# A change to a kernel

A Trainium2 kernel in raw Bass for eight cores. Each change is traced through the code before it is run; then its result is given, and at the end why.

## The inputs

From the reference program:

~~~python
kernel_name = 'mk_vit_tower_d1_tok_img4096_r4_a9e5e8'
~~~

The reference program's inputs, by name, type and shape, before any split over the cores:

~~~text
x: float32 [32, 64, 64, 2]
L0_tok_A_abslog: float32 [64, 64]
L0_tok_A_phase: float32 [64, 64]
L0_attn_Wq: float32 [1024, 4096]
L0_attn_Wk: float32 [1024, 1024]
L0_attn_Wv: float32 [1024, 1024]
L0_attn_Wo: float32 [4096, 1024]
L0_ffn_gate_w: float32 [8, 1024]
L0_ffn_base_w: float32 [1024, 1024]
L0_ffn_base_b: float32 [1024]
L0_ffn_lora_A: float32 [8, 16, 1024]
L0_ffn_lora_B: float32 [8, 1024, 16]
~~~

## The kernel

This version passes the check below. Parts that the changes do not touch are left out, as marked.

~~~python
from contextlib import ExitStack
import numpy as np
import concourse.bass as bass
from concourse import mybir
F32 = mybir.dt.float32
F16 = mybir.dt.float16
BF16 = mybir.dt.bfloat16
ALU = mybir.AluOpType
ACT = mybir.ActivationFunctionType
X = mybir.AxisListType.X
CORES = 8
P = 128
BATCH, POS, NST = 32, 64, 64
SEQS = BATCH // CORES
HID = 1024
HALF = HID // 2
TOK = SEQS * POS
TILES = TOK // P
KC = HID // P
HEADS, KVH, DH = 32, 8, 128
GRP = HEADS // KVH
H2 = GRP // 2
QW, KVW = GRP * DH, 2 * DH
GW = QW + KVW
STEPS = KVH * TILES
NE, RANK = 8, 16
ER = NE * RANK
AGW = ER + NE
PARTS = (F16, BF16)
SCORE = 1.0 / float(np.sqrt(DH))
LORA_SCALE = 2.0
EPS = 1e-5
BIG = 1e30
COARSE = 16
FINE = HID // COARSE
HH = P // NST
HJ = POS // HH
CHUNK = 8
CHUNKS = HJ // CHUNK
MC = COARSE + 1
MAGIC = 12582912.0
PI = float(np.pi)
PAIRS = KC // 2
AUX = ["ag"] + [("base", c) for c in range(KC)] + ["lb"]
AUX_PER_GROUP = 2
PIECES, GROUP_END, AUX_END = [], [], {}
for g in range(KVH):
    PIECES += [("w", g, i) for i in range(PAIRS)]
    GROUP_END.append(len(PIECES))
# ... lines 50 to 53 left out
STAGE = 4
SLOT = 2 * GW
WO_N = HEADS // 2
WO_RING = 6
WO_LAG = 4
WO_EARLY = 3
def wo_slot(m):
    return m % WO_EARLY if m < 3 * WO_EARLY else m % (2 * WO_EARLY)
def wo_before(m):
    return max((x for x in range(m) if wo_slot(x) == wo_slot(m)), default=None)
WO_AHEAD = 4
WO_TAIL = {(0, "kvB"): [(0, 0), (0, 1)], (0, "t"): [(1, 0)], (0, "pt"): [(1, 1)], (0, "s"): [(2, 0), (2, 1)],
           (1, "v1"): [(3, 0)], (1, "pt"): [(3, 1)]}
WO_ORDER = []
for x in range(WO_AHEAD, WO_N + WO_LAG):
    WO_ORDER += [(1, x - WO_LAG)] + ([(0, x)] if x < WO_N else [])
def constants():
    p = np.arange(P)
    pos = p % POS
    inv = (1.0 / (np.float32(10000.0) ** (2.0 * np.arange(DH // 2, dtype=np.float32) / np.float32(DH)))).astype(np.float32)
    fr = pos[:, None].astype(np.float32) * inv[None, :]
    causal = pos[:, None] >= np.arange(POS)[None, :]
    s, t = p[:, None], p[None, :]
    mid = POS // 2 - 1
    cum = ((s % POS <= t % POS) * 1.0 - (s % POS <= mid) * 1.0) * (s // POS == t // POS) / 16.0
    mult = [FINE * a for a in range(COARSE)] + [1] + list(range(FINE))
    return {
        "ident": np.eye(P, dtype=np.float32),
        "rope": (np.sqrt(SCORE) * np.concatenate([np.cos(fr), np.sin(fr), -np.sin(fr)], axis=1)).astype(np.float32),
        "masks": np.concatenate([np.where(causal, 0.0, -BIG), (pos[:, None] <= np.arange(POS)[None, :]) * 1.0], axis=1).astype(np.float32),
        "cum": cum.astype(np.float32),
        "mult": np.broadcast_to(np.array(mult, np.float32), (P, len(mult))).copy(),
        "before": np.broadcast_to((np.arange(NE)[None, :] < np.arange(NE)[:, None]).astype(np.float32).reshape(1, NE * NE), (P, NE * NE)).copy(),
    }
class Names:
    pass
class Region:
    def __init__(self, tensor, words):
        self.tensor, self.words, self.used = tensor, words, 0
    def take(self, *shape, dt=F32):
        n = int(np.prod(shape))
        w = n if dt == F32 else n // 2
        assert self.used + w <= self.words, (self.used, w, self.words)
        flat = self.tensor[:, self.used:self.used + w]
        self.used += w
        if dt != F32:
            flat = flat.bitcast(dt)
        names = "abcde"[:len(shape)]
        return flat.rearrange(f"p ({' '.join(names)}) -> p {' '.join(names)}", **dict(zip(names, shape)))
def positive(eng, sem, value):
    if value > 0:
        eng.wait_ge(sem, value)
def tokens_stage(nc, io, m):
    sem = m.sem
# ... lines 108 to 112 left out
    h_done = sem("h_done")
    m.h_copied = [sem(f"h_copied{hh}") for hh in range(HH)]
    A = Region(m.work, m.work_words)
    params, cs = A.take(2, HJ), A.take(2, HJ, SEQS)
# ... lines 117 to 122 left out
    B = Region(m.base, m.base_words)
    gre, gim = (B.take(HJ, SEQS, COARSE) for _ in range(2))
    q1, q2, q3, q4 = (B.take(CHUNK, SEQS, COARSE) for _ in range(4))
    own = lambda hh: slice(hh * NST, (hh + 1) * NST)
# ... lines 127 to 135 left out
    def multipliers(act):
        act.dma_start(mult, io["mult"]).then_inc(mult_in, 16)
    def sync(sp):
        sp.dma_start(params.rearrange("p a j -> p (a j)"), io["params"]).then_inc(params_in, 16)
        sp.dma_start(cs.rearrange("p r j c -> p (r j c)"), io["x"]).then_inc(c_in, 16)
    def decays(pool):
        pool.wait_ge(params_in, 16)
        pool.wait_ge(mult_in, 16)
        nc.gpsimd.tensor_tensor(d1, by_coarse(la), mc, ALU.mult).then_inc(dec_arg, 1)
        for q in range(CHUNKS):
            nc.gpsimd.tensor_tensor(d2[:, chunk(q), :], by_fine(la, q), mf, ALU.mult).then_inc(dec_arg, 1)
    def powers(pool):
        pool.wait_ge(dec_done, 1)
        pool.wait_ge(coarse_trig, 1)
        nc.gpsimd.tensor_tensor(pim, s1[:, :, 0:COARSE], d1[:, :, 0:COARSE], ALU.mult).then_inc(coarse_done, 1)
        nc.gpsimd.tensor_tensor(pre, c1[:, :, 0:COARSE], d1[:, :, 0:COARSE], ALU.mult).then_inc(coarse_done, 1)
    def factors(pool, q):
        pool.wait_ge(coeffs, 1)
        pool.wait_ge(coarse_done, 2)
        positive(pool, g_im, q)
        nc.gpsimd.tensor_tensor(q3, outer(0, q), inner(pim, q), ALU.mult)
        nc.gpsimd.tensor_tensor(q4, outer(1, q), inner(pre, q), ALU.mult).then_inc(g_pool, 1)
        pool.wait_ge(fine_trig, q + 1)
        pool.wait_ge(dec_done, q + 2)
        nc.gpsimd.tensor_tensor(s2[:, chunk(q), :], s2[:, chunk(q), :], d2[:, chunk(q), :], ALU.mult).then_inc(fine_im, 1)
# ... lines 161 to 174 left out
    def decay_coarse(act):
        act.wait_ge(dec_arg, 1)
        nc.scalar.activation(d1, d1, ACT.Exp).then_inc(dec_done, 1)
    def decay_fine(act):
        for q in range(CHUNKS):
            act.wait_ge(dec_arg, q + 2)
            nc.scalar.activation(d2[:, chunk(q), :], d2[:, chunk(q), :], ACT.Exp).then_inc(dec_done, 1)
    def trig_coarse(act):
        a = nc.scalar.activation
        act.wait_ge(coarse_turns, 1)
        a(c1, t1, ACT.Abs).then_inc(mags, 1)
        a(s1, t1, ACT.Sin, scale=-2 * PI)
        act.wait_ge(mags, 1)
        a(c1, c1, ACT.Sin, bias=m.halfpi[:], scale=-2 * PI).then_inc(coarse_trig, 1)
    def trig_fine(act, q):
        a = nc.scalar.activation
        act.wait_ge(fine_turns, q + 1)
        a(c2[:, chunk(q), :], t2[:, chunk(q), :], ACT.Abs).then_inc(mags, 1)
        a(s2[:, chunk(q), :], t2[:, chunk(q), :], ACT.Sin, scale=-2 * PI)
        act.wait_ge(mags, q + 2)
        a(c2[:, chunk(q), :], c2[:, chunk(q), :], ACT.Sin, bias=m.halfpi[:], scale=-2 * PI).then_inc(fine_trig, 1)
    def copied(q, hh):
        return m.hT[own(hh)].rearrange("p a (c j) -> p j c a", c=SEQS)[:, chunk(q)], pH[hh][q]
    def copy(act, q, hh):
        act.wait_ge(h_done, q + 1)
        dst, src = copied(q, hh)
        nc.scalar.activation(dst, src, ACT.Copy).then_inc(m.h_copied[hh], 1)
    def copy_dve(dve, q, hh):
        dve.wait_ge(h_done, q + 1)
        dst, src = copied(q, hh)
        nc.vector.tensor_copy(dst, src).then_inc(m.h_copied[hh], 1)
    def vector(dve):
        v = nc.vector
        count = [0]
        def done(ins):
            count[0] += 1
            ins.then_inc(link, 1)
            return count[0]
        def after(c):
            dve.wait_ge(link, c)
        def reduced(t, k, angle, by, signal):
            after(done(v.tensor_tensor(t, angle, by, ALU.mult)))
            after(done(v.tensor_scalar(k, t, MAGIC, None, ALU.add)))
            f = lambda x: x.rearrange("p j n -> p (j n)")
            v.scalar_tensor_tensor(f(t), f(k), MAGIC, f(t), ALU.subtract, ALU.subtract).then_inc(signal, 1)
        def fine(q):
            reduced(t2[:, chunk(q), :], c2[:, chunk(q), :], by_fine(u, q), mf, fine_turns)
        def fine_real(q):
            dve.wait_ge(fine_trig, q + 1)
            dve.wait_ge(dec_done, q + 2)
            v.tensor_tensor(c2[:, chunk(q), :], c2[:, chunk(q), :], d2[:, chunk(q), :], ALU.mult).then_inc(fine_re, 1)
        def factor(q):
            positive(dve, g_re, q)
            v.tensor_tensor(q1, outer(0, q), inner(pre, q), ALU.mult)
            after(done(v.tensor_tensor(q2, outer(1, q), inner(pim, q), ALU.mult)))
            v.tensor_tensor(gre[:, chunk(q)], q1, q2, ALU.subtract).then_inc(g_re, 1)
            fine_real(q)
            dve.wait_ge(g_pool, q + 1)
            f = lambda x: x.rearrange("p j c a -> p (j c a)")
            v.scalar_tensor_tensor(f(gim[:, chunk(q)]), f(q3), -1.0, f(q4), ALU.mult, ALU.subtract).then_inc(g_im, 1)
# ... lines 235 to 281 left out
def norm_stage(nc, io, m):
    sem = m.sem
# ... lines 284 to 288 left out
    TURNS = COARSE // 4
    B = Region(m.base, m.base_words)
# ... lines 291 to 295 left out
    R = [m.bank[4 + i] for i in range(4)]
    pX = [[m.bank[2 * t + j][:].rearrange("p (c n) -> p c n", c=4) for j in range(2)] for t in range(TILES)]
    half = lambda j: slice(j * HALF, (j + 1) * HALF)
    def rows(pe):
        for hh in range(HH):
            pe.wait_ge(m.h_copied[hh], CHUNKS)
        for a in range(COARSE):
            last = nc.tensor.transpose(R[a // TURNS][:, (a % TURNS) * P:(a % TURNS + 1) * P], m.hT[:, a, :], m.ident[:])
            if a % TURNS == TURNS - 1:
                last.then_inc(rows_done, 1)
    def kept(t, i):
        n = TURNS * FINE
        return (m.ht[:, t, i * n:(i + 1) * n].rearrange("p (a b) -> p a b", a=TURNS),
                R[i][:].rearrange("p (a x b) -> p x a b", a=TURNS, x=HH)[:, t])
    def keep(act, t, i):
        act.wait_ge(rows_done, i + 1)
        dst, src = kept(t, i)
        nc.scalar.activation(dst, src, ACT.Copy).then_inc(kept_rows[t], 1)
    def moments(dve, t, i):
        n = TURNS * FINE
        dve.wait_ge(kept_rows[t], i + 1)
        nc.vector.bn_stats(st[:, t, i, :], m.ht[:, t, i * n:(i + 1) * n]).then_inc(stats, 1)
    def variances(dve):
        v = nc.vector
        dve.wait_ge(stats, TILES * COARSE // TURNS)
        for t in range(TILES):
            v.memset(carry[:, t:t + 1], 0.0)
            last = v.bn_aggr(mv[:, t, :], st[:, t])
        last.then_inc(var_ready, 1)
    def root(act):
        act.wait_ge(var_ready, 1)
        nc.scalar.activation(sd[:], mv[:, :, 1:2], ACT.Sqrt, bias=m.eps[:]).then_inc(sd_ready, 1)
    def normalise(dve):
        v = nc.vector
        dve.wait_ge(sd_ready, 1)
        v.reciprocal(rs[:], sd[:]).then_inc(rs_ready, 1)
        dve.wait_ge(rs_ready, 1)
        dve.wait_ge(var_ready, 1)
        v.scalar_tensor_tensor(shift[:], mv[:, 1, 0:1], -1.0, rs[:, 1, :], ALU.mult, ALU.mult).then_inc(shift_ready, 1)
        for j in range(2):
            v.tensor_scalar(xn[:, 0, half(j)], m.ht[:, 0, half(j)], mv[:, 0, 0:1], rs[:, 0, :], ALU.subtract, ALU.mult).then_inc(xn_ready[0], 1)
    def normalise_act(act):
        act.wait_ge(shift_ready, 1)
        for j in range(2):
            nc.scalar.activation(xn[:, 1, half(j)], m.ht[:, 1, half(j)], ACT.Identity, bias=shift[:], scale=rs[:, 1, :]).then_inc(xn_ready[1], 1)
    def transposes(pe):
        for j in range(2):
            for t in range(TILES):
                pe.wait_ge(xn_ready[t], j + 1)
                for c in range(4 * j, 4 * j + 4):
                    last = nc.tensor.transpose(pX[t][j][:, c % 4, :], xn[:, t, c * P:(c + 1) * P], m.ident[:])
                last.then_inc(x_t, 1)
    def columns(x, t, j):
        return x[:, 4 * j:4 * j + 4, :].rearrange("p k (c x j) -> p x k c j", c=SEQS, x=HH)[:, t]
    def features(t, j):
        return pX[t][j].rearrange("p k (c j) -> p k c j", c=SEQS)
    def high(act, j):
        for t in range(TILES):
            act.wait_ge(x_t, TILES * j + t + 1)
            nc.scalar.activation(columns(m.xh, t, j), features(t, j), ACT.Copy).then_inc(x_hi, 1)
    def low(dve, j):
        for t in range(TILES):
            dve.wait_ge(x_hi, TILES * j + t + 1)
            nc.vector.tensor_tensor(columns(m.xl, t, j), features(t, j), columns(m.xh, t, j), ALU.subtract).then_inc(x_lo, 1)
# ... lines 360 to 362 left out
def weights_stage(nc, io, m):
    sem = m.sem
# ... lines 365 to 381 left out
    def split(eng, count):
        positive(eng, w_first, min(count, PAIRS))
        positive(eng, w_ready, count - PAIRS)
    def load(eng, k):
        staged, _, src = parts(k)
        split(eng, k - STAGE + 1)
        eng.dma_start(staged, src).then_inc(w_in[k % STAGE], 16)
    def high(act, k):
        staged, dst, _ = parts(k)
        act.wait_ge(w_in[k % STAGE], 16 * (k // STAGE + 1))
        if PIECES[k][0] == "w":
            positive(act, m.q_done, (PIECES[k][1] - 1) * TILES)
        nc.scalar.activation(dst[0], staged, ACT.Copy).then_inc(w_high, 1)
    def low_pool(pool, k):
        staged, dst, _ = parts(k)
        pool.wait_ge(w_high, k + 1)
        nc.gpsimd.tensor_tensor(dst[1], staged, dst[0], ALU.subtract).then_inc(w_first, 1)
    def low(dve, k):
        staged, dst, _ = parts(k)
        dve.wait_ge(w_high, k + 1)
        nc.vector.tensor_tensor(dst[1], staged, dst[0], ALU.subtract).then_inc(w_ready, 1)
    m.weights_split = split
    return dict(load=load, high=high, low=low, low_pool=low_pool)
def wo_weights_stage(nc, io, m):
    sem = m.sem
    wo_in = [sem(f"wo_in{i}") for i in range(2 * WO_EARLY)]
    wo_high, wo_low = sem("wo_high"), sem("wo_low")
    m.wo_used = sem("wo_used")
    N = 2 * HID
    D = Region(m.work, m.work_words)
# ... lines 412 to 418 left out
    def low_done(eng, x):
        eng.wait_ge(wo_low, x + 1)
    def load(eng, x):
        slot, before = wo_slot(x), wo_before(x)
        if before is not None:
            low_done(eng, before)
        elif slot < WO_EARLY:
            m.weights_split(eng, len(PIECES))
        else:
            eng.wait_ge(m.o_copied, STEPS)
        turn = sum(wo_slot(y) == slot for y in range(x))
        eng.dma_start(slots[slot].rearrange("p (i n) -> p i n", i=2), io["wo"][x]).then_inc(wo_in[slot], 16)
    def high(act, x):
        slot = wo_slot(x)
        act.wait_ge(wo_in[slot], 16 * sum(wo_slot(y) == slot for y in range(x + 1)))
        if x < WO_RING:
            act.wait_ge(m.q_done, STEPS - TILES if x < per else STEPS)
        else:
            act.wait_ge(m.wo_used, x - WO_RING + 1)
        nc.scalar.activation(m.WoS[x % WO_RING][0], slots[slot], ACT.Copy).then_inc(wo_high, 1)
    def low(dve, x):
        slot, part = wo_slot(x), m.WoS[x % WO_RING]
        dve.wait_ge(wo_high, x + 1)
        nc.vector.tensor_tensor(part[1], slots[slot], part[0], ALU.subtract).then_inc(wo_low, 1)
    return dict(load=load, high=high, low=low, low_done=low_done)
def attention_stage(nc, io, m):
    sem, bank = m.sem, m.bank
    ident, rope, masks, cum, xh, xl = m.ident, m.rope, m.masks, m.cum, m.xh, m.xl
    W = Region(m.work, m.work_words)
    KV = W.take(2, TILES, KVW)
    K, V = KV[:, :, :, 0:DH], KV[:, :, :, DH:KVW]
    kx, gate, Ek, eGn = (W.take(TILES, DH) for _ in range(4))
    eG, KR, KD = (W.take(2, TILES, DH) for _ in range(3))
    kt1, kt2 = (W.take(TILES, 2, DH // 2) for _ in range(2))
    qnb, qsum, qrs = (W.take(2, GRP) for _ in range(3))
    knb, ksum, krs = (W.take(TILES) for _ in range(3))
    snb, ssum, srs = (W.take(2, 4) for _ in range(3))
    E, QR, QD = (W.take(2, GRP, DH) for _ in range(3))
    t1, t2 = (W.take(GRP, 2, DH // 2) for _ in range(2))
    QT, ET = W.take(2, 2, GRP, POS, dt=F16), W.take(2, GRP, POS)
    KRT, KDT = W.take(2, P, dt=F16), W.take(P)
    Lm, Es, PR = (W.take(2, 4, POS) for _ in range(3))
    PT = W.take(2, H2 * P)
    QP, KVP = bank[0:2], bank[2][:].rearrange("p (t d) -> p t d", t=TILES)
    TQ, TE = (bank[i][:].rearrange("p (h d) -> p h d", h=GRP) for i in (3, 4))
    KG = bank[5][:].rearrange("p (i d) -> p i d", i=4)
    G, KRP, KDP = KG[:, 0:TILES, :], KG[:, TILES, :], KG[:, TILES + 1, :]
    SC, PTP = bank[6][:, 0:4 * POS].rearrange("p (j t) -> p j t", j=4), bank[6][:, 0:H2 * P]
    LT = bank[6][:, 4 * POS:].rearrange("p (h t) -> p h t", h=GRP)
    OP = bank[7][:].rearrange("p (b h t) -> p b h t", b=2, h=GRP)
    own = lambda b: slice(b * POS, (b + 1) * POS)
    kv_done, kv_copied, q_done = sem("kv_done"), sem("kv_copied"), sem("q_done")
    qmax_ready, q_read, qexp_done, q_roped, qrs_ready, q_decayed = (sem(n) for n in
        ("qmax_ready", "q_read", "qexp_done", "q_roped", "qrs_ready", "q_decayed"))
    kmax_ready, kexp_done, k_terms, k_roped, krs_ready, k_decayed = (sem(n) for n in
        ("kmax_ready", "kexp_done", "k_terms", "k_roped", "krs_ready", "k_decayed"))
    kabs_done, knegexp_done, kln_done, gate_ready, G_done, eG_done = (sem(n) for n in
        ("kabs_done", "knegexp_done", "kln_done", "gate_ready", "G_done", "eG_done"))
    t_done, kt_done, qt_copied, kt_high, kt_copied, qt_low = (sem(n) for n in
        ("t_done", "kt_done", "qt_copied", "kt_high", "kt_copied", "qt_low"))
    sc_done, smax_ready, sexp_done, srs_ready, p_ready = (sem(n) for n in
        ("sc_done", "smax_ready", "sexp_done", "srs_ready", "p_ready"))
    pt_done, pt_copied, o_half, o_done, o_copied = (sem(n) for n in ("pt_done", "pt_copied", "o_half", "o_done", "o_copied"))
    mask_ready = sem("mask_ready")
    m.kv_copied, m.q_done, m.o_copied, m.q_read, m.qexp_done, m.qt_copied, m.qt_low = (
        kv_copied, q_done, o_copied, q_read, qexp_done, qt_copied, qt_low)
    m.kt_copied, m.pt_copied = kt_copied, pt_copied
    def run(even, odd, fns, beside):
        for n in range(STEPS + 3):
            for name, lag in (odd if n % 2 else even):
                if lag is None:
                    if n // TILES < KVH:
                        fns[name](n // TILES)
                elif 0 <= n - lag < STEPS:
                    fns[name](n - lag, (n - lag) % 2)
                beside(n, name)
    def constants_low(pool):
        pool.wait_ge(m.ident_in, 16)
        nc.gpsimd.tensor_copy(m.identb[:], ident[:]).then_inc(mask_ready, 1)
        pool.wait_ge(m.consts_in, 48)
        nc.gpsimd.tensor_copy(m.maskb[:], masks[:, 0, :]).then_inc(mask_ready, 1)
    def tensor(pe, beside):
        mm = nc.tensor.matmul
        def project(out, g, t, cols, chunks):
            tok = slice(t * P, (t + 1) * P)
            for c in chunks:
                wv = [m.Wg[g % 2][i][:, c, cols] for i in range(2)]
                mm(out, xh[:, c, tok], wv[0], start=(c == 0), stop=False, skip_group_check=True)
                mm(out, xh[:, c, tok], wv[1], start=False, stop=False, skip_group_check=True)
                last = mm(out, xl[:, c, tok], wv[0], start=False, stop=(c == KC - 1), skip_group_check=True)
            return last
        def kv(g, t):
            positive(pe, kv_copied, g)
            for i in range(PAIRS):
                m.weights_split(pe, GROUP_END[g] - PAIRS + i + 1)
                if g == 0 and t == 0:
                    pe.wait_ge(m.x_split, TILES * (i // 2 + 1))
                last = project(KVP[:, t, :], g, t, slice(QW, GW), range(2 * i, 2 * i + 2))
            last.then_inc(kv_done, 1)
        def kv_second(g):
            if g == 0:
                kv(0, 0)
            kv(g, 1)
        def kv_first(g):
            if g + 1 < KVH:
                kv(g + 1, 0)
        def transposes(n, p):
            g, t = n // TILES, n % TILES
            pe.wait_ge(q_roped, n + 1)
            pe.wait_ge(q_decayed, n + 1)
            pe.wait_ge(k_roped, g + 1)
            pe.wait_ge(k_decayed, g + 1)
            positive(pe, qt_copied, 2 * n)
            positive(pe, kt_copied, n)
            positive(pe, qt_low, n)
            nc.tensor.transpose(KRP, KR[:, g % 2, t, :], ident[:])
            nc.tensor.transpose(KDP, KD[:, g % 2, t, :], ident[:]).then_inc(kt_done, 1)
            for h in range(GRP):
                nc.tensor.transpose(TQ[:, h, :], QR[:, p, h, :], ident[:])
            for h in range(GRP):
                last = nc.tensor.transpose(TE[:, h, :], QD[:, p, h, :], ident[:])
            last.then_inc(t_done, 1)
        def q(n, p, chunks):
            return project(QP[p][:], n // TILES, n % TILES, slice(0, QW), chunks)
        def q_first(n, p):
            if n >= 2:
                pe.wait_ge(q_read, n - 1)
                pe.wait_ge(qexp_done, n - 1)
            q(n, p, range(KC // 2))
        def q_fifth(n, p):
            q(n, p, [KC // 2])
        def q_sixth(n, p):
            q(n, p, [KC // 2 + 1])
        def q_last(n, p):
            q(n, p, range(KC - 2, KC)).then_inc(q_done, 1)
        def cumulate(g):
            pe.wait_ge(gate_ready, g + 1)
            positive(pe, eG_done, g)
            positive(pe, kt_copied, TILES * g)
            mm(G.rearrange("p t d -> p (t d)"), cum[:], gate[:].rearrange("p t d -> p (t d)"), start=True, stop=True,
               skip_group_check=True).then_inc(G_done, 1)
        def scores(n, p):
            if n == 0:
                pe.wait_ge(mask_ready, 2)
            positive(pe, pt_copied, n)
            mm(SC, m.identb[:], m.maskb[:].unsqueeze(1).broadcast_to([P, 4, POS]), start=True, stop=False, skip_group_check=True)
            pe.wait_ge(qt_copied, 2 * (n + 1))
            pe.wait_ge(qt_low, n + 1)
            pe.wait_ge(kt_copied, n + 1)
            for hp in range(H2):
                for b in range(2):
                    rows = lambda x: QT[:, x, b, 2 * hp:2 * hp + 2, :].rearrange("p h t -> p (h t)")
                    for i, (x, y) in enumerate(((0, 0), (0, 1), (1, 0))):
                        mm(SC[:, 2 * hp + b, :], rows(x), KRT[:, y, own(b)], start=False, stop=(i == 2), skip_group_check=True)
            for b in range(2):
                last = mm(LT[own(b)].rearrange("p h t -> p (h t)"), KDT[:, own(b)], ET[:, b].rearrange("p h t -> p (h t)"),
                          start=True, stop=True, skip_group_check=True)
            last.then_inc(sc_done, 1)
        def p_transpose(n, p):
            pe.wait_ge(p_ready, n + 1)
            for hp in range(H2):
                last = nc.tensor.transpose(PTP[:, hp * P:(hp + 1) * P], PR[:, p, 2 * hp:2 * hp + 2, :].rearrange("p b t -> p (b t)"), ident[:])
            last.then_inc(pt_done, 1)
        def values(n, p, b, done):
            mm(OP[:, b].rearrange("p h t -> p (h t)"), V[own(b), (n // TILES) % 2, n % TILES, :], PT[own(b), p, :],
               start=True, stop=True, skip_group_check=True).then_inc(done, 1)
        def v_first(n, p):
            pe.wait_ge(pt_copied, n + 1)
            positive(pe, o_copied, n)
            values(n, p, 0, o_half)
        def v_second(n, p):
            pe.wait_ge(o_half, n + 1)
            values(n, p, 1, o_done)
        pe.wait_ge(m.consts_in, 48)
        run([("kvB", None), ("v1", 3), ("qa", 0), ("t", 1), ("q5", 0), ("pt", 2), ("q6", 0), ("qc", 0), ("s", 1), ("G", None), ("v0", 2)],
            [("v1", 3), ("qa", 0), ("q5", 0), ("q6", 0), ("qc", 0), ("t", 1), ("pt", 2), ("kvA", None), ("s", 1), ("v0", 2)],
            {"kvA": kv_first, "kvB": kv_second, "qa": q_first, "G": cumulate, "q5": q_fifth, "q6": q_sixth, "qc": q_last, "t": transposes,
             "s": scores, "pt": p_transpose, "v0": v_first, "v1": v_second}, beside)
    def scalar(act, beside):
        a = nc.scalar.activation
        def q_exp(n, p):
            act.wait_ge(q_done, n + 1)
            act.wait_ge(qmax_ready, n + 1)
            positive(act, q_decayed, n - 1)
            for h in range(GRP):
                last = a(E[:, p, h, :], QP[p][:, h * DH:(h + 1) * DH], ACT.Exp, bias=qnb[:, p, h:h + 1],
                         accum_out=qsum[:, p, h:h + 1])
            last.then_inc(qexp_done, 1)
        def s_exp(n, p):
            act.wait_ge(smax_ready, n + 1)
            positive(act, p_ready, n - 1)
            for j in range(4):
                last = a(Es[:, p, j, :], SC[:, j, :], ACT.Exp, bias=snb[:, p, j:j + 1], accum_out=ssum[:, p, j:j + 1])
            last.then_inc(sexp_done, 1)
        def kv_copy(g):
            act.wait_ge(kv_done, TILES * (g + 1))
            if g >= 2:
                act.wait_ge(k_roped, g - 1)
                act.wait_ge(gate_ready, g - 1)
                act.wait_ge(o_done, TILES * (g - 1))
            a(KV[:, g % 2], KVP, ACT.Copy).then_inc(kv_copied, 1)
        def gates(g):
            act.wait_ge(kv_copied, g + 1)
            positive(act, gate_ready, g)
            a(kx, K[:, g % 2], ACT.Abs).then_inc(kabs_done, 1)
            act.wait_ge(kabs_done, g + 1)
            a(kx, kx, ACT.Exp, scale=-1.0).then_inc(knegexp_done, 1)
            act.wait_ge(knegexp_done, g + 1)
            a(kx, kx, ACT.Ln, bias=1.0).then_inc(kln_done, 1)
        def k_exp(g):
            act.wait_ge(kmax_ready, g + 1)
            positive(act, k_decayed, g)
            for t in range(TILES):
                last = a(Ek[:, t, :], K[:, g % 2, t, :], ACT.Exp, bias=knb[:, t:t + 1], accum_out=ksum[:, t:t + 1])
            last.then_inc(kexp_done, 1)
        def t_copy(n, p):
            act.wait_ge(kt_done, n + 1)
            positive(act, sc_done, n)
            a(KRT[:, 0, :], KRP, ACT.Copy)
            a(KDT, KDP, ACT.Copy).then_inc(kt_high, 1)
            act.wait_ge(t_done, n + 1)
            for src, dst in ((TQ, QT[:, 0]), (TE, ET[:])):
                a(dst.rearrange("p b h t -> p h b t"), src[:].rearrange("p h (b t) -> p h b t", b=2), ACT.Copy).then_inc(qt_copied, 1)
        def decays(g):
            act.wait_ge(G_done, g + 1)
            positive(act, q_decayed, TILES * (g - 1))
            positive(act, k_decayed, g)
            a(eG[:, g % 2], G, ACT.Exp)
            a(eGn, G, ACT.Exp, scale=-1.0).then_inc(eG_done, 1)
        def o_copy(n, p):
            act.wait_ge(o_done, n + 1)
            g, t = n // TILES, n % TILES
            for x in range(HH):
                dst = m.oT[:, x, g * GRP:(g + 1) * GRP, 2 * t * HJ:2 * (t + 1) * HJ].rearrange("p h (b j) -> p b h j", b=2)
                last = a(dst, OP[:, :, :, x * HJ:(x + 1) * HJ], ACT.Copy, scale=0.5)
            last.then_inc(o_copied, 1)
        run([("qe", 1), ("se", 2), ("kvc", None), ("kg", None), ("o", 3), ("tc", 1), ("ke", None), ("d", None)],
            [("qe", 1), ("se", 2), ("o", 3), ("tc", 1)],
            {"kvc": kv_copy, "kg": gates, "ke": k_exp, "d": decays, "qe": q_exp, "tc": t_copy, "se": s_exp, "o": o_copy}, beside)
    def vector(dve, beside):
        v = nc.vector
        def rope_tab(table, dims):
            for _ in range(len(dims) - len(table.shape)):
                table = table.unsqueeze(1)
            return table.broadcast_to(dims)
        cos, sines = rope[:, 0, :], rope[:, 1:3, :]
        def q_max(n, p):
            dve.wait_ge(q_done, n + 1)
            positive(dve, qexp_done, n - 1)
            v.tensor_reduce(qnb[:, p, :], QP[p][:].rearrange("p (h d) -> p h d", h=GRP), X, ALU.max, negate=True).then_inc(qmax_ready, 1)
        def q_rope(n, p):
            q4 = QP[p][:].rearrange("p (h x d) -> p h x d", h=GRP, x=2)
            dims = [P, GRP, 2, DH // 2]
            dve.wait_ge(qexp_done, n + 1)
            positive(dve, q_roped, n)
            v.tensor_tensor(t1[:], q4, rope_tab(cos, dims), ALU.mult)
            v.tensor_tensor(t2[:, :, ::-1, :], q4, rope_tab(sines, dims), ALU.mult).then_inc(q_read, 1)
            dve.wait_ge(q_read, n + 1)
            positive(dve, t_done, n - 1)
            v.tensor_tensor(QR[:, p].rearrange("p h d -> p (h d)"), t1[:].rearrange("p h x d -> p (h x d)"),
                            t2[:].rearrange("p h x d -> p (h x d)"), ALU.add).then_inc(q_roped, 1)
        def q_decay(n, p):
            g, t = n // TILES, n % TILES
            dve.wait_ge(qexp_done, n + 1)
            dve.wait_ge(eG_done, g + 1)
            v.reciprocal(qrs[:, p, :], qsum[:, p, :]).then_inc(qrs_ready, 1)
            dve.wait_ge(qrs_ready, n + 1)
            positive(dve, t_done, n - 1)
            for h in range(GRP):
                last = v.scalar_tensor_tensor(QD[:, p, h, :], E[:, p, h, :], qrs[:, p, h:h + 1], eG[:, g % 2, t, :], ALU.mult, ALU.mult)
            last.then_inc(q_decayed, 1)
        def s_soft(n, p):
            dve.wait_ge(sc_done, n + 1)
            positive(dve, pt_copied, n - 1)
            v.scalar_tensor_tensor(Lm[:, p], LT, BIG, masks[:, 1, :].unsqueeze(1).broadcast_to([P, GRP, POS]), ALU.min, ALU.mult)
            positive(dve, sexp_done, n - 1)
            v.tensor_reduce(snb[:, p, :], SC, X, ALU.max, negate=True).then_inc(smax_ready, 1)
        def s_prob(n, p):
            dve.wait_ge(sexp_done, n + 1)
            v.reciprocal(srs[:, p, :], ssum[:, p, :]).then_inc(srs_ready, 1)
            dve.wait_ge(srs_ready, n + 1)
            positive(dve, pt_done, n - 1)
            v.tensor_tensor(PR[:, p], Es[:, p], srs[:, p, :].unsqueeze(2).broadcast_to([P, 4, POS]), ALU.mult).then_inc(p_ready, 1)
        def k_rope(g):
            Kg = K[:, g % 2]
            k4 = Kg.rearrange("p t (x d) -> p t x d", x=2)
            dims = [P, TILES, 2, DH // 2]
            dve.wait_ge(kv_copied, g + 1)
            positive(dve, kexp_done, g)
            v.tensor_reduce(knb, Kg, X, ALU.max, negate=True).then_inc(kmax_ready, 1)
            positive(dve, k_roped, g)
            v.tensor_tensor(kt1[:], k4, rope_tab(cos, dims), ALU.mult)
# ... lines 711 to 718 left out
        def k_tlow(n, p):
            dve.wait_ge(kt_high, n + 1)
            v.tensor_tensor(KRT[:, 1, :], KRP, KRT[:, 0, :], ALU.subtract).then_inc(kt_copied, 1)
        def q_tlow(n, p):
            dve.wait_ge(qt_copied, 2 * n + 1)
            v.tensor_tensor(QT[:, 1].rearrange("p b h t -> p h b t"), TQ[:].rearrange("p h (b t) -> p h b t", b=2),
                            QT[:, 0].rearrange("p b h t -> p h b t"), ALU.subtract).then_inc(qt_low, 1)
        def k_decay(g):
            dve.wait_ge(kexp_done, g + 1)
            dve.wait_ge(eG_done, g + 1)
            v.reciprocal(krs, ksum).then_inc(krs_ready, 1)
            dve.wait_ge(krs_ready, g + 1)
            positive(dve, t_done, TILES * (g - 1))
            for t in range(TILES):
                last = v.scalar_tensor_tensor(KD[:, g % 2, t, :], Ek[:, t, :], krs[:, t:t + 1], eGn[:, t, :], ALU.mult, ALU.mult)
            last.then_inc(k_decayed, 1)
        def pt_add(n, p):
            dve.wait_ge(pt_done, n + 1)
            positive(dve, o_done, n - 1)
            v.tensor_tensor(PT[:, p, :], PTP, Lm[:, p].rearrange("p h t -> p (h t)"), ALU.add).then_inc(pt_copied, 1)
        dve.wait_ge(m.consts_in, 48)
        run([("qm", 1), ("ss", 2), ("qr", 1), ("qd", 1), ("sp", 2), ("kr", None), ("ktl", 1), ("qtl", 1), ("pta", 2)],
            [("qm", 1), ("ss", 2), ("qr", 1), ("kd", None), ("qd", 1), ("sp", 2), ("ktl", 1), ("qtl", 1), ("pta", 2)],
            {"kr": k_rope, "kd": k_decay, "qm": q_max, "qr": q_rope, "qd": q_decay, "ktl": k_tlow, "qtl": q_tlow, "ss": s_soft,
             "sp": s_prob, "pta": pt_add}, beside)
    return dict(tensor=tensor, scalar=scalar, vector=vector, constants_low=constants_low)
def output_stage(nc, io, m, wo):
    sem, bank = m.sem, m.bank
    D = Region(m.work, m.work_words)
    D.used = m.late_words
    xn, lw = D.take(TILES, HID), D.take(TILES, NE, RANK)
    x2h, x2l = D.take(TILES, KC, P, dt=F16), D.take(TILES, KC, P, dt=F16)
    lwh, lwl = D.take(TILES, P, dt=F16), D.take(TILES, P, dt=F16)
    st, mv, sd, rs = D.take(TILES, 2, 6), D.take(TILES, 2), D.take(TILES, 1), D.take(TILES, 1)
    carry = D.take(1)
    lg, ew, sel, rank, wf = (D.take(TILES, NE) for _ in range(5))
    gt, eq = D.take(TILES, NE, NE), D.take(TILES, NE, NE)
    top, ntop, wsum, wr = (D.take(TILES, 1) for _ in range(4))
    Y = [[bank[0], bank[1]], [bank[3], bank[4]]]
    XT = [bank[i][:].rearrange("p (c n) -> p c n", c=4) for i in (5, 6)]
    F = [[bank[7], bank[2]], [bank[3], bank[4]]]
    LG, LWT = bank[0], bank[1]
    y_done = [sem(f"y_done{t}") for t in range(TILES)]
    h2_ready, stats, var_ready, sd_ready, rs_ready, xn_ready, hb_ready = (sem("o_" + n) for n in
        ("h2_ready", "stats", "var_ready", "sd_ready", "rs_ready", "xn_ready", "hb_ready"))
    x_t, x_hi, x_lo, lg_done, top_ready, ew_ready, lw_ready, lw_t, lw_hi, lw_lo, f_done, fin_ready, out_done = (sem("o_" + n) for n in
        ("x_t", "x_hi", "x_lo", "lg_done", "top_ready", "ew_ready", "lw_ready", "lw_t", "lw_hi", "lw_lo", "f_done", "fin_ready", "out_done"))
    link, link2 = sem("o_link"), sem("o_link2")
    cols = lambda y: slice(y * HALF, (y + 1) * HALF)
    def project(pe, t, x, ys=(0, 1)):
        for y in ys:
            if x == 0:
                if t == 0:
                    pe.wait_ge(m.q_read, STEPS - 1 + y)
                    pe.wait_ge(m.qexp_done, STEPS - 1 + y)
                else:
                    pe.wait_ge(m.qt_copied, 2 * STEPS)
                    pe.wait_ge(m.qt_low, STEPS)
            pe.wait_ge(m.o_copied, ((2 * x + 1) // GRP + 1) * TILES)
            wo["low_done"](pe, x)
            for i in range(2):
                head = 2 * x + i
                for part in range(2):
                    w = m.WoS[x % WO_RING][part][:, i * HID + y * HALF:i * HID + (y + 1) * HALF]
                    last = nc.tensor.matmul(Y[t][y][:], m.oT[:, t, head, :], w, start=(head == 0 and part == 0),
                                            stop=(head == HEADS - 1 and part == 1))
        if x == WO_N - 1:
            last.then_inc(y_done[t], 1)
        elif t == 1:
            last.then_inc(m.wo_used, 1)
    def x_transpose(pe, t):
        pe.wait_ge(xn_ready, t + 1)
        if t == 0:
            pe.wait_ge(m.pt_copied, STEPS)
            pe.wait_ge(m.kt_copied, STEPS)
        positive(pe, x_lo, t)
        for c in range(KC):
            last = nc.tensor.transpose(XT[c // 4][:, c % 4, :], xn[:, t, c * P:(c + 1) * P], m.ident[:])
        last.then_inc(x_t, 1)
    def gates(pe, t):
        pe.wait_ge(x_lo, t + 1)
        pe.wait_ge(h2_ready, t + 1)
        positive(pe, lw_ready, t)
        m.weights_split(pe, AUX_END["ag"])
        for c in range(KC):
            nc.tensor.matmul(LG[:, 0:AGW], x2h[:, t, c, :], m.AG[0][:, c, :], start=(c == 0), stop=False)
            nc.tensor.matmul(LG[:, 0:AGW], x2h[:, t, c, :], m.AG[1][:, c, :], start=False, stop=False)
            last = nc.tensor.matmul(LG[:, 0:AGW], x2l[:, t, c, :], m.AG[0][:, c, :], start=False, stop=(c == KC - 1))
        last.then_inc(lg_done, 1)
    def base(pe, t, y):
        mm = nc.tensor.matmul
        if t == 0:
            pe.wait_ge(m.o_copied, STEPS)
            pe.wait_ge(m.kv_copied, KVH)
            m.weights_split(pe, len(PIECES))
        for c in range(KC):
            mm(F[t][y][:], x2h[:, t, c, :], m.BT[0][:, c, cols(y)], start=(c == 0), stop=False)
            mm(F[t][y][:], x2h[:, t, c, :], m.BT[1][:, c, cols(y)], start=False, stop=False)
            mm(F[t][y][:], x2l[:, t, c, :], m.BT[0][:, c, cols(y)], start=False, stop=False)
    def lw_transpose(pe, t):
        pe.wait_ge(lw_ready, t + 1)
        positive(pe, lw_lo, t)
        nc.tensor.transpose(LWT[:, 0:P], lw[:, t].rearrange("p e r -> p (e r)"), m.ident[:]).then_inc(lw_t, 1)
    def lora(pe, t):
        pe.wait_ge(lw_lo, t + 1)
        for y in range(2):
            for i, (w, x) in enumerate(((lwh, 0), (lwh, 1), (lwl, 0))):
                last = nc.tensor.matmul(F[t][y][:], w[:, t, :], m.LB[x][:, cols(y)], start=False, stop=(i == 2))
            last.then_inc(f_done, 1)
    def root(act, t):
        act.wait_ge(var_ready, t + 1)
        nc.scalar.activation(sd[:, t, :], mv[:, t, 1:2], ACT.Sqrt, bias=m.eps[:]).then_inc(sd_ready, 1)
    def high(act, t):
        act.wait_ge(x_t, t + 1)
        for j in range(2):
            nc.scalar.activation(x2h[:, t, 4 * j:4 * j + 4, :], XT[j], ACT.Copy).then_inc(x_hi, 1)
    def weigh(act, t):
        act.wait_ge(top_ready, t + 1)
        nc.scalar.activation(ew[:, t, :], lg[:, t, :], ACT.Exp, bias=ntop[:, t, :]).then_inc(ew_ready, 1)
    def lw_high(act, t):
        act.wait_ge(lw_t, t + 1)
        nc.scalar.activation(lwh[:, t, :], LWT[:, 0:P], ACT.Copy).then_inc(lw_hi, 1)
    v = nc.vector
    def residual(dve, t):
        dve.wait_ge(y_done[t], 1)
        for y in range(2):
            hs = m.ht[:, t, cols(y)]
            v.tensor_tensor(hs, Y[t][y][:], hs, ALU.add).then_inc(h2_ready if y else stats, 1)
        for y in range(2):
            dve.wait_ge(h2_ready if y else stats, t + 1 if y else 2 * t + 1)
            last = v.bn_stats(st[:, t, y, :], m.ht[:, t, cols(y)])
        last.then_inc(stats, 1)
        dve.wait_ge(stats, 2 * t + 2)
        v.memset(carry, 0.0)
        v.bn_aggr(mv[:, t, :], st[:, t]).then_inc(var_ready, 1)
    def normalise(dve, t):
        dve.wait_ge(sd_ready, t + 1)
        v.reciprocal(rs[:, t, :], sd[:, t, :]).then_inc(rs_ready, 1)
        dve.wait_ge(rs_ready, t + 1)
        dve.wait_ge(var_ready, t + 1)
        v.tensor_scalar(xn[:, t, :], m.ht[:, t, :], mv[:, t, 0:1], rs[:, t, :], ALU.subtract, ALU.mult).then_inc(xn_ready, 1)
    def add_bias(pool, t):
        pool.wait_ge(xn_ready, t + 1)
        nc.gpsimd.tensor_tensor(m.ht[:, t, :], m.ht[:, t, :], m.bias[:], ALU.add).then_inc(hb_ready, 1)
    def low(dve, t):
        for j in range(2):
            dve.wait_ge(x_hi, 2 * t + j + 1)
            last = v.tensor_tensor(x2l[:, t, 4 * j:4 * j + 4, :], XT[j], x2h[:, t, 4 * j:4 * j + 4, :], ALU.subtract)
        last.then_inc(x_lo, 1)
    def gating(dve, t):
        dve.wait_ge(lg_done, t + 1)
        count = [6 * t]
        def step(ins):
            count[0] += 1
            ins.then_inc(link, 1)
            dve.wait_ge(link, count[0])
# ... lines 875 to 879 left out
        step(v.tensor_tensor(eq[:, t], other, me, ALU.is_equal))
        v.tensor_scalar(ntop[:, t, :], top[:, t, :], -1.0, None, ALU.mult).then_inc(top_ready, 1)
        step(v.tensor_tensor(eq[:, t], eq[:, t], m.before[:], ALU.mult))
        step(v.tensor_tensor(gt[:, t], gt[:, t], eq[:, t], ALU.add))
# ... lines 884 to 888 left out
        def step(ins):
            count[0] += 1
            ins.then_inc(link2, 1)
            dve.wait_ge(link2, count[0])
# ... lines 893 to 898 left out
    def lw_low(dve, t):
        dve.wait_ge(lw_hi, t + 1)
        v.tensor_tensor(lwl[:, t, :], LWT[:, 0:P], lwh[:, t, :], ALU.subtract).then_inc(lw_lo, 1)
    def finish(dve, t):
        dve.wait_ge(hb_ready, t + 1)
        for y in range(2):
            dve.wait_ge(f_done, 2 * t + y + 1)
            hs = m.ht[:, t, cols(y)]
            v.tensor_tensor(hs, F[t][y][:], hs, ALU.add).then_inc(fin_ready, 1)
    def store(eng, t):
        for y in range(2):
            eng.wait_ge(fin_ready, 2 * t + y + 1)
            eng.dma_start(io["out"][t * P:(t + 1) * P, cols(y)], m.ht[:, t, cols(y)]).then_inc(out_done, 16)
    def stored(eng):
        eng.wait_ge(out_done, 16 * 2 * TILES)
# ... lines 914 to 917 left out
def build(nc, io):
    with ExitStack() as ctx:
        m = Names()
        m.sb = lambda name, shape, dt=F32: ctx.enter_context(nc.sbuf_tensor(name, shape, dt))
        m.sem = lambda name: ctx.enter_context(nc.semaphore(name))
# ... lines 923 to 926 left out
        m.oT_words = m.sb("oT", [P, TILES * HEADS * P // 2])
# ... lines 928 to 931 left out
        m.oT = m.oT_words[:].bitcast(BF16).rearrange("p (t h n) -> p t h n", t=TILES, h=HEADS)
# ... lines 933 to 938 left out
        m.cum, m.before, m.bias = m.sb("cum", [P, P]), m.sb("before", [P, NE, NE]), m.sb("bias", [P, HID])
        m.eps, m.halfpi = m.sb("eps", [P, 1]), m.sb("halfpi", [P, 1])
        m.bank = [ctx.enter_context(nc.psum_tensor(f"bank{i}", [P, HALF], F32)) for i in range(8)]
# ... lines 942 to 979 left out
        def _(pool):
            tok["decays"](pool)
            tok["powers"](pool)
            for q in range(CHUNKS):
                tok["factors"](pool, q)
            for k in range(PAIRS):
                wts["low_pool"](pool, k)
            att["constants_low"](pool)
            pool.wait_ge(late_in, 32)
            for t in range(TILES):
                out["add_bias"](pool, t)
# ... lines 991 to 996 left out
            def between(n, name):
                for x, y in WO_TAIL.get((n - STEPS, name), []):
                    out["project"](pe, 0, x, (y,))
# ... lines 1000 to 1038 left out
            def between(n, name):
                for k in highs.get((n, name), []):
                    wts["high"](act, k)
                for x in wo_highs.get((n, name), []):
                    wo["high"](act, x)
# ... lines 1044 to 1069 left out
            def between(n, name):
                for k in lows.get((n, name), []):
                    wts["low"](dve, k)
                for x in wo_lows.get((n, name), []):
                    wo["low"](dve, x)
# ... lines 1075 to 1092 left out
def kernel(x, L0_tok_A_abslog, L0_tok_A_phase, L0_attn_Wq, L0_attn_Wk, L0_attn_Wv, L0_attn_Wo, L0_ffn_gate_w, L0_ffn_base_w,
# ... lines 1094 to 1113 left out
    C = np.asarray(x).reshape(CORES, SEQS, HH, HJ, NST, 2).transpose(0, 2, 4, 5, 3, 1).reshape(CORES, P, 2 * HJ * SEQS)
    maps = [{**shared, "x": flat(C[i])} for i in range(CORES)]
    nc = Bacc("TRN2", target_bir_lowering=False, num_devices=1)
    io = {k: nc.dram_tensor(f"in_{k}", a.shape, mybir.dt.from_np(a.dtype), kind="ExternalInput").ap() for k, a in maps[0].items()}
    io["out"] = nc.dram_tensor("out_rows", (TOK, HID), F32, kind="ExternalOutput").ap()
    build(nc, io)
    maps = [{f"in_{k}": a for k, a in one.items()} for one in maps]
    done = run_bass_kernel_spmd(nc, maps, core_ids=list(range(CORES)))
# ... lines 1122 to 1124 left out
~~~

## The check

Each version is built for the chip and then run in the instruction-level simulator with its race detector on. The run must end, and the outputs must be finite and agree with the reference within bounds. A version can fail by a data race, a semaphore race, a deadlock, NaN or inf, wrong values, a read of memory that it has not written, or a refusal by the build. The simulator fills memory that was never written with NaN and refuses most reads of bytes that still belong to an earlier tile.

## Change 1, to the kernel above

~~~diff
--- before.py
+++ after.py
@@ -63,7 +63,7 @@
     return max((x for x in range(m) if wo_slot(x) == wo_slot(m)), default=None)
 WO_AHEAD = 4
 WO_TAIL = {(0, "kvB"): [(0, 0), (0, 1)], (0, "t"): [(1, 0)], (0, "pt"): [(1, 1)], (0, "s"): [(2, 0), (2, 1)],
-           (1, "v1"): [(3, 0)], (1, "pt"): [(3, 1)]}
+           (1, "v"): [(3, 0)], (1, "pt"): [(3, 1)]}
 WO_ORDER = []
 for x in range(WO_AHEAD, WO_N + WO_LAG):
     WO_ORDER += [(1, x - WO_LAG)] + ([(0, x)] if x < WO_N else [])
@@ -465,7 +465,7 @@
     G, KRP, KDP = KG[:, 0:TILES, :], KG[:, TILES, :], KG[:, TILES + 1, :]
     SC, PTP = bank[6][:, 0:4 * POS].rearrange("p (j t) -> p j t", j=4), bank[6][:, 0:H2 * P]
     LT = bank[6][:, 4 * POS:].rearrange("p (h t) -> p h t", h=GRP)
-    OP = bank[7][:].rearrange("p (b h t) -> p b h t", b=2, h=GRP)
+    OP = [bank[i][:, 0:GRP * POS].rearrange("p (h t) -> p h t", h=GRP) for i in (7, 4)]
     own = lambda b: slice(b * POS, (b + 1) * POS)
     kv_done, kv_copied, q_done = sem("kv_done"), sem("kv_copied"), sem("q_done")
     qmax_ready, q_read, qexp_done, q_roped, qrs_ready, q_decayed = (sem(n) for n in
@@ -478,7 +478,7 @@
         ("t_done", "kt_done", "qt_copied", "kt_high", "kt_copied", "qt_low"))
     sc_done, smax_ready, sexp_done, srs_ready, p_ready = (sem(n) for n in
         ("sc_done", "smax_ready", "sexp_done", "srs_ready", "p_ready"))
-    pt_done, pt_copied, o_half, o_done, o_copied = (sem(n) for n in ("pt_done", "pt_copied", "o_half", "o_done", "o_copied"))
+    pt_done, pt_copied, o_done, o_copied = (sem(n) for n in ("pt_done", "pt_copied", "o_done", "o_copied"))
     mask_ready = sem("mask_ready")
     m.kv_copied, m.q_done, m.o_copied, m.q_read, m.qexp_done, m.qt_copied, m.qt_low = (
         kv_copied, q_done, o_copied, q_read, qexp_done, qt_copied, qt_low)
@@ -531,6 +531,7 @@
             positive(pe, qt_copied, 2 * n)
             positive(pe, kt_copied, n)
             positive(pe, qt_low, n)
+            positive(pe, o_copied, n - 1)
             nc.tensor.transpose(KRP, KR[:, g % 2, t, :], ident[:])
             nc.tensor.transpose(KDP, KD[:, g % 2, t, :], ident[:]).then_inc(kt_done, 1)
             for h in range(GRP):
@@ -579,21 +580,17 @@
             for hp in range(H2):
                 last = nc.tensor.transpose(PTP[:, hp * P:(hp + 1) * P], PR[:, p, 2 * hp:2 * hp + 2, :].rearrange("p b t -> p (b t)"), ident[:])
             last.then_inc(pt_done, 1)
-        def values(n, p, b, done):
-            mm(OP[:, b].rearrange("p h t -> p (h t)"), V[own(b), (n // TILES) % 2, n % TILES, :], PT[own(b), p, :],
-               start=True, stop=True, skip_group_check=True).then_inc(done, 1)
-        def v_first(n, p):
+        def values(n, p):
             pe.wait_ge(pt_copied, n + 1)
             positive(pe, o_copied, n)
-            values(n, p, 0, o_half)
-        def v_second(n, p):
-            pe.wait_ge(o_half, n + 1)
-            values(n, p, 1, o_done)
+            for b in range(2):
+                mm(OP[b].rearrange("p h t -> p (h t)"), V[own(b), (n // TILES) % 2, n % TILES, :], PT[own(b), p, :],
+                   start=True, stop=True, skip_group_check=True).then_inc(o_done, 1)
         pe.wait_ge(m.consts_in, 48)
-        run([("kvB", None), ("v1", 3), ("qa", 0), ("t", 1), ("q5", 0), ("pt", 2), ("q6", 0), ("qc", 0), ("s", 1), ("G", None), ("v0", 2)],
-            [("v1", 3), ("qa", 0), ("q5", 0), ("q6", 0), ("qc", 0), ("t", 1), ("pt", 2), ("kvA", None), ("s", 1), ("v0", 2)],
+        run([("kvB", None), ("qa", 0), ("t", 1), ("q5", 0), ("pt", 2), ("q6", 0), ("qc", 0), ("s", 1), ("G", None), ("v", 2)],
+            [("qa", 0), ("q5", 0), ("q6", 0), ("qc", 0), ("t", 1), ("pt", 2), ("kvA", None), ("s", 1), ("v", 2)],
             {"kvA": kv_first, "kvB": kv_second, "qa": q_first, "G": cumulate, "q5": q_fifth, "q6": q_sixth, "qc": q_last, "t": transposes,
-             "s": scores, "pt": p_transpose, "v0": v_first, "v1": v_second}, beside)
+             "s": scores, "pt": p_transpose, "v": values}, beside)
     def scalar(act, beside):
         a = nc.scalar.activation
         def q_exp(n, p):
@@ -615,7 +612,7 @@
             if g >= 2:
                 act.wait_ge(k_roped, g - 1)
                 act.wait_ge(gate_ready, g - 1)
-                act.wait_ge(o_done, TILES * (g - 1))
+                act.wait_ge(o_done, 2 * TILES * (g - 1))
             a(KV[:, g % 2], KVP, ACT.Copy).then_inc(kv_copied, 1)
         def gates(g):
             act.wait_ge(kv_copied, g + 1)
@@ -646,13 +643,13 @@
             a(eG[:, g % 2], G, ACT.Exp)
             a(eGn, G, ACT.Exp, scale=-1.0).then_inc(eG_done, 1)
         def o_copy(n, p):
-            act.wait_ge(o_done, n + 1)
+            act.wait_ge(o_done, 2 * (n + 1))
             g, t = n // TILES, n % TILES
-            for x in range(HH):
-                dst = m.oT[:, x, g * GRP:(g + 1) * GRP, 2 * t * HJ:2 * (t + 1) * HJ].rearrange("p h (b j) -> p b h j", b=2)
-                last = a(dst, OP[:, :, :, x * HJ:(x + 1) * HJ], ACT.Copy, scale=0.5)
+            for b in range(2):
+                dst = m.oT[:, :, g * GRP:(g + 1) * GRP, (2 * t + b) * HJ:(2 * t + b + 1) * HJ]
+                last = a(dst, OP[b].rearrange("p h (x j) -> p x h j", x=HH), ACT.Copy, scale=0.5)
             last.then_inc(o_copied, 1)
-        run([("qe", 1), ("se", 2), ("kvc", None), ("kg", None), ("o", 3), ("tc", 1), ("ke", None), ("d", None)],
+        run([("qe", 1), ("se", 2), ("o", 3), ("kvc", None), ("kg", None), ("tc", 1), ("ke", None), ("d", None)],
             [("qe", 1), ("se", 2), ("o", 3), ("tc", 1)],
             {"kvc": kv_copy, "kg": gates, "ke": k_exp, "d": decays, "qe": q_exp, "tc": t_copy, "se": s_exp, "o": o_copy}, beside)
     def vector(dve, beside):
@@ -734,7 +731,7 @@
             last.then_inc(k_decayed, 1)
         def pt_add(n, p):
             dve.wait_ge(pt_done, n + 1)
-            positive(dve, o_done, n - 1)
+            positive(dve, o_done, 2 * (n - 1))
             v.tensor_tensor(PT[:, p, :], PTP, Lm[:, p].rearrange("p h t -> p (h t)"), ALU.add).then_inc(pt_copied, 1)
         dve.wait_ge(m.consts_in, 48)
         run([("qm", 1), ("ss", 2), ("qr", 1), ("qd", 1), ("sp", 2), ("kr", None), ("ktl", 1), ("qtl", 1), ("pta", 2)],
@@ -754,9 +751,9 @@
     lg, ew, sel, rank, wf = (D.take(TILES, NE) for _ in range(5))
     gt, eq = D.take(TILES, NE, NE), D.take(TILES, NE, NE)
     top, ntop, wsum, wr = (D.take(TILES, 1) for _ in range(4))
-    Y = [[bank[0], bank[1]], [bank[3], bank[4]]]
+    Y = [[bank[0], bank[1]], [bank[3], bank[2]]]
     XT = [bank[i][:].rearrange("p (c n) -> p c n", c=4) for i in (5, 6)]
-    F = [[bank[7], bank[2]], [bank[3], bank[4]]]
+    F = [[bank[7], bank[4]], [bank[3], bank[2]]]
     LG, LWT = bank[0], bank[1]
     y_done = [sem(f"y_done{t}") for t in range(TILES)]
     h2_ready, stats, var_ready, sd_ready, rs_ready, xn_ready, hb_ready = (sem("o_" + n) for n in
@@ -774,6 +771,7 @@
                 else:
                     pe.wait_ge(m.qt_copied, 2 * STEPS)
                     pe.wait_ge(m.qt_low, STEPS)
+                    pe.wait_ge(m.kv_copied, KVH)
             pe.wait_ge(m.o_copied, ((2 * x + 1) // GRP + 1) * TILES)
             wo["low_done"](pe, x)
             for i in range(2):
@@ -809,7 +807,6 @@
         mm = nc.tensor.matmul
         if t == 0:
             pe.wait_ge(m.o_copied, STEPS)
-            pe.wait_ge(m.kv_copied, KVH)
             m.weights_split(pe, len(PIECES))
         for c in range(KC):
             mm(F[t][y][:], x2h[:, t, c, :], m.BT[0][:, c, cols(y)], start=(c == 0), stop=False)
~~~

### Trace

1. The diff, hunk by hunk.
- `WO_TAIL`: key `(1, "v1")` becomes `(1, "v")`.
- `OP`: one tile over bank 7 becomes `[bank[i][:, 0:GRP * POS] ... for i in (7, 4)]`, 256 fp32 columns each; bank 4 is also `TE`.
- Semaphore `o_half` goes.
- `transposes`: adds `positive(pe, o_copied, n - 1)`.
- `v_first`/`v_second` become one `values`, with two increments of `o_done`; the PE run lists lose `v1`.
- `kv_copy`, `o_copy` and `pt_add`: `o_done` thresholds are doubled.
- `o_copy`: loops over b instead of x. The ACT even list moves `o` before `kvc`.
- `Y[1]` becomes banks 3, 2; `F[0]` banks 7, 4; `F[1]` banks 3, 2.
- `project` t=1 gains `kv_copied`; `base` loses it.

2. Row tiles and the lost `o_half` wait. The b=0 matmul contracts partitions 0–63 and b=1 contracts 64–127, so they are different row tiles and may run concurrently. The Trainium skill's PSUM page says different row tiles must not access one bank at the same time. The old pair shared bank 7 and was separated by `o_half`. The new pair writes banks 7 and 4. Each output is 128 partitions by 256 columns, 1 KiB, inside one bank. The reason for the removed wait is gone.

3. Does `OP[1]` overwrite a live `TE`? In PE step s the order is t(s-1), s(s-1), v(s-2). Scores(s-1) waits `qt_copied, 2 * (n + 1)` = 2s, and `t_copy` raises it once after TQ and once after TE. At s=2: t(1), scores wait 4, then v(0). At s=9: scores(8) waits 18, then v(7). At s=16: scores(15) waits 32, then v(14). At s=17 only v(15) runs, after that same 32. TE's only printed reader is `t_copy`; `q_tlow` reads TQ, bank 3. Closed by the scores wait.

4. Does the next TE transpose overwrite `OP[1]`? At step s+1, t(s) needs the copy of v(s-2) done, meaning `o_copied` ≥ s-1. The added line with n=s asks exactly s-1. For n=2: 1, item 0. For n=9: 8, items 0–7. For n=15: 14, items 0–13, the last being v(13) of step 15. For n=0 and 1 nothing was written there. `start=True` of b=1 clears bank 4's bits only after TE was read, and transposes do not accumulate across heads. Closed.

5. `values` against its own previous use: `positive(pe, o_copied, n)` covers items 0..n-1 for both banks. `o_copied` is incremented on the second activation only. ScalarE's queue is strict FIFO by the skill, and the increment follows both reads. Closed.

6. `o_done` counts. Item n produces increments 2n+1 and 2n+2. `o_copy` waits 2(n+1): both. The skill's TensorE page states that matmuls complete in program order, so an even count names whole items. `kv_copy(g)` overwrites V slot g%2, last read by items up to 2g-3; the threshold 2·2·(g-1)=4g-4 is items 0..2g-3. For g=2: 4; for g=7: 24. `pt_add(n)` reuses `PT[:, p]` from n-2 and waits 2(n-1), items 0..n-2; for n=15 it is 28. All match, and one engine makes every increment, so no other producer can meet these waits.

7. Does the `o_copy` layout hold? HJ=32, HH=2. Old destination column: 2t·32 + b·32 + j in oT index x. New: `(2 * t + b) * HJ` + j over all x (oT's first free axis, size 2). Source `p h (x j) -> p x h j` gives [128, 2, 4, 32], and the destination slice is [128, 2, 4, 32]. Same elements, three free dims on each side. ACT may read PSUM fp32 and write bf16 SBUF. Every element is still written once.

8. Can the new order deadlock? PE step n+1: t(n) waits o(n-2). ACT reaches it after qe(n) and se(n-1). qe(n) needs `q_done` of PE step n and `qm(n)` of DVE; se(n-1) needs `sc_done` of PE step n and `ss(n-1)`, DVE's second entry. o(n-2) needs v(n-2), the end of PE step n. No dependency returns to t(n). In an even step n, o(n-3) precedes `kvc`; v(n-3) ended PE step n-1, so moving `o` up costs no cycle. v(n-2) waits pta(n-2), which follows ktl/qtl(n-1); those need t(n-1), earlier in the same PE step. On even steps DVE's `kr` needs `kv_copied`, fed by kvB at that step's start and ACT's `kvc`. The last items: v(15) at n=17, o(15) at n=18 in the even ACT list. STEPS+3=19 trips, n=0..18, so o(15) runs.

9. The hooks. `beside(n, name)` runs for every name. At n=17 the odd list now has `pt` before `v`, so project(0, 3, y=1) precedes y=0. The halves use separate banks 1 and 0, start only at head 0, and t=0 never increments `wo_used`, so order is free. Both wait `low_done(3)` and `o_copied` ≥ ((7)//4+1)·2=4, long met. v(15) still follows project(3, 1), as v0(15) did before.

10. A question: does moving `o` in the ACT list reorder `highs` or `wo_highs`? Their dictionaries sit in the left-out lines. If one even step keyed pieces at both `kvc` or `kg` and `o`, the order of `w_high` would swap. The printed lines do not show such keys; this stays an unseen risk.

11. Output banks. Y[1][1] is now bank 2 (KVP), last read by `kv_copy`, closed by the added `pe.wait_ge(m.kv_copied, KVH)` at x==0. Y[1][0] stays bank 3, closed by `qt_copied` 32 and `qt_low` 16. F[0] = banks 7 and 4: `pe.wait_ge(m.o_copied, STEPS)` closes both OP readers, and TE was read before scores(15). The `kv_copied` wait removed from `base` had guarded bank 2, which F[0] no longer uses. F[0] is disjoint from Y[1], so base t=0 does not disturb a pending t=1 sum. F[1] reuses Y[1]'s banks pairwise as a set 3, 2; gates(1) waits `h2_ready` 2, after `residual` has added both halves. The PE order of these calls is in left-out lines.

12. Early use of bank 4: R[0] in the norm stage. The first TE write precedes the first OP[1] write and its ordering is untouched. Bank 2 before attention is likewise untouched. No printed line still names `o_half`, `v0` or `v1`.

13. Weighing. No fault follows from the printed lines. The riskiest new access is b=1 writing bank 4 over TE, closed on one side by scores' `qt_copied` wait and on the other by `positive(pe, o_copied, n - 1)`. The residual doubt is the unseen ACT hook tables of step 10. The forecast is that the version passes.

Verdict before the run: it passes the check (chance of passing: 85 in 100).

### Result

The version passed the check. It also gave the right result on a Trainium2 chip.

## Why change 1 passed

A near version failed with a data race:

~~~text
PsumBankConflict: PSUM bank conflict (core 0): Activation READ(bank4) and the earlier PE WRITE(bank4) both use PSUM bank 4, partitions 0-31, and nothing orders them: the earlier instruction is PE instruction #1440 and engine Activation is only synchronized with PE instructions through #1428.
Prior Instruction I-2194 :  PE Matmult out=[dt.float32@bank4_set:[[512, 128], [1, 512]]] in=[dt.bfloat16@group0_set+3584:[[12288, 128], [1, 512]], dt.bfloat16@oT_set+4224:[[8192, 128], [1, 128]]] start_tensor_calc=False stop_tensor_calc=False tile_size=(128, 128) tile_position=(0, 0)  update:S[wo_used]++1
[cut]
~~~

From that version to this one:

~~~diff
--- before.py
+++ after.py
@@ -752,7 +752,7 @@
     gt, eq = D.take(TILES, NE, NE), D.take(TILES, NE, NE)
     top, ntop, wsum, wr = (D.take(TILES, 1) for _ in range(4))
-    Y = [[bank[0], bank[1]], [bank[3], bank[4]]]
+    Y = [[bank[0], bank[1]], [bank[3], bank[2]]]
     XT = [bank[i][:].rearrange("p (c n) -> p c n", c=4) for i in (5, 6)]
-    F = [[bank[7], bank[2]], [bank[3], bank[4]]]
+    F = [[bank[7], bank[4]], [bank[3], bank[2]]]
     LG, LWT = bank[0], bank[1]
     y_done = [sem(f"y_done{t}") for t in range(TILES)]
@@ -772,4 +772,5 @@
                     pe.wait_ge(m.qt_copied, 2 * STEPS)
                     pe.wait_ge(m.qt_low, STEPS)
+                    pe.wait_ge(m.kv_copied, KVH)
             pe.wait_ge(m.o_copied, ((2 * x + 1) // GRP + 1) * TILES)
             wo["low_done"](pe, x)
@@ -807,5 +808,4 @@
         if t == 0:
             pe.wait_ge(m.o_copied, STEPS)
-            pe.wait_ge(m.kv_copied, KVH)
             m.weights_split(pe, len(PIECES))
         for c in range(KC):
~~~

The most fragile place is where output banks reuse attention banks. `OP[1]` now lives in bank 4, read by `o_copy` until item 15. `project(pe, 1, x)` starts early: at x=0 its `o_copied` wait is (1//4+1)·2 = 2, and `qt_copied` and `qt_low` show that TE and TQ have been read, not that `o_copy` has read item 15.

The near version kept `Y[1][1]` on bank 4. Its message names a PE write to bank 4 that updates `wo_used`, unordered with an Activation read. The read is `o_copy`'s, since `qt_copied` 32 already covers `t_copy`, the other attention reader of bank 4 on ScalarE; it is most likely that of item 15. Twelve matmuls lead from #1428 to #1440, with #1440 as the twelfth, if #1428 is the last value matmul: four of `project(0, 3, y=0)` and eight of `project(1, 0)`.

Here `Y[1][1]` is bank 2, whose last reader is `kv_copy`, closed by the added `pe.wait_ge(m.kv_copied, KVH)`. Bank 4 goes to `F[0]`, where `base` waits `o_copied` to reach `STEPS`, 16. In the kernel before the change, bank 4 held only TE in attention, so `qt_copied` 32 was enough. The rule is the message's bank-conflict check; the Trainium skill's PSUM page also makes two engines on one bank and quadrant at the same time an error.

The trace in hindsight. The forecast was right. Step 11 decided it: bank 2 under the added `kv_copied` wait, bank 4 behind `o_copied` 16. Step 3's "At s=17 only v(15) runs" holds only of the three entries that step lists and is false of the whole PE step: `pt` has lag 2, so p_transpose(15) runs there too, with the WO_TAIL projections of n=17; the TE conclusion stands. The counts recompute: 2s gives 4, 18 and 32; n-1 gives 1, 8 and 14; 4g-4 gives 4 and 24; pt_add at n=15 gives 28. Step 10 rested on the left-out hook tables, and step 11 left the PE call order open; the pass settles both for the simulated order.

To carry over. When a PSUM bank gains a new long-lived reader, recheck every later tile on that bank: its wait must count that reader's last use, not only the old tenant's, especially where the later writer starts early.
